# Attention pipeline: interleaving of the row-max score matmuls with the score matmuls on the tensor engine, and a finer split of the low-part subtractions on the vector engine with their semaphore counts

A Trainium2 kernel in raw Bass, reviewed for correctness before it was run.

## The reference

~~~python
import numpy as np
import jax
import jax.numpy as jnp
def _softmax(x, axis=-1):
    return jax.nn.softmax(x, axis=axis)
def _gelu(x):
    return jax.nn.gelu(x, approximate=True)
def _silu(x):
    return jax.nn.silu(x)
def _sigmoid(x):
    return jax.nn.sigmoid(x)
def _layernorm(x, axis=-1, eps=1e-05):
    m = jnp.mean(x, axis=axis, keepdims=True)
    v = jnp.var(x, axis=axis, keepdims=True)
    return (x - m) / jnp.sqrt(v + eps)
def _scatter_add(tgt, idx, src, axis=0):
    return tgt.at[idx].add(src)
def _segment_sum(src, seg, n):
    return jax.ops.segment_sum(src, seg, n)
kernel_name = 'mk_recurrent_d1_jaxref_r8_d548a4'
def setup_inputs(seed: int=0):
    np.random.seed(seed)
    _w = jnp.asarray
    def _L0_attn_setup():
        import jax, jax.numpy as jnp
        import numpy as np
        import math
        INPUT_WIDTH = 128
        KEY_WIDTH = 64
        VALUE_WIDTH = 64
        NUM_HEADS = 16
        key = jax.random.key(seed)
        k_x, k_q, k_k, k_v, k_p = jax.random.split(key, 5)
        n, s = (2, 256)
        scale = 1.0 / math.sqrt(INPUT_WIDTH)
        X = jax.random.normal(k_x, (n, s, INPUT_WIDTH), dtype=jnp.float32)
        Wq = jax.random.uniform(k_q, (INPUT_WIDTH, NUM_HEADS * KEY_WIDTH), jnp.float32, -scale, scale)
        Wk = jax.random.uniform(k_k, (INPUT_WIDTH, NUM_HEADS * KEY_WIDTH), jnp.float32, -scale, scale)
        Wv = jax.random.uniform(k_v, (INPUT_WIDTH, NUM_HEADS * VALUE_WIDTH), jnp.float32, -scale, scale)
        p_scale = 1.0 / math.sqrt(NUM_HEADS * VALUE_WIDTH)
        Wpost = jax.random.uniform(k_p, (NUM_HEADS * VALUE_WIDTH, INPUT_WIDTH), jnp.float32, -p_scale, p_scale)
        return {'X': X, 'Wq': Wq, 'Wk': Wk, 'Wv': Wv, 'Wpost': Wpost}
    _L0_attn_in = _L0_attn_setup()
    def _L0_ffn_setup():
        import jax, jax.numpy as jnp
        import numpy as np
        BLOCK_SIZE = 32
        FP6_E2M3_MAX = 7.5
        def _build_fp6_e2m3_grid():
            vals = set()
            for bits in range(64):
                s = bits >> 5 & 1
                e = bits >> 3 & 3
                m = bits & 7
                v = m / 8.0 if e == 0 else (1.0 + m / 8.0) * 2.0 ** (e - 1)
                vals.add(-v if s else v)
            return np.array(sorted(vals), dtype=np.float32)
        _GRID = jnp.asarray(_build_fp6_e2m3_grid())
        def _nearest_on_grid(x, grid):
            idx = jnp.clip(jnp.searchsorted(grid, x), 0, grid.shape[0] - 1)
            idx_lo = jnp.maximum(idx - 1, 0)
            v_hi = grid[idx]
            v_lo = grid[idx_lo]
            return jnp.where(jnp.abs(x - v_lo) <= jnp.abs(x - v_hi), v_lo, v_hi)
        def _mx_quantize(t, eps=1e-30):
            rows, K = t.shape
            blocks = t.reshape(rows, K // BLOCK_SIZE, BLOCK_SIZE)
            scales = jnp.maximum(jnp.max(jnp.abs(blocks), axis=-1) / FP6_E2M3_MAX, eps)
            q = _nearest_on_grid(blocks / scales[..., None], _GRID)
            return (q, scales)
        key = jax.random.key(seed)
        k1, k2, k3 = jax.random.split(key, 3)
        x = jax.random.normal(k1, (8, 1024, 128), dtype=jnp.float32)
        weight = jax.random.normal(k2, (128, 128), dtype=jnp.float32) * 0.02
        bias = jax.random.normal(k3, (128,), dtype=jnp.float32) * 0.02
        return {'x': x, 'weight': weight, 'bias': bias}
    _L0_ffn_in = _L0_ffn_setup()
    _d = {'L0_attn_X': _L0_attn_in['X'], 'L0_attn_Wq': _L0_attn_in['Wq'], 'L0_attn_Wk': _L0_attn_in['Wk'], 'L0_attn_Wv': _L0_attn_in['Wv'], 'L0_attn_Wpost': _L0_attn_in['Wpost'], 'L0_ffn_weight': _L0_ffn_in['weight'], 'L0_ffn_bias': _L0_ffn_in['bias']}
    _x0 = _d['L0_attn_X']
    _d['L0_attn_X'] = jax.random.normal(jax.random.fold_in(jax.random.key(seed), 1), (4, 1024, 128), dtype=_x0.dtype)
    del _x0
    return _d
def reference(L0_attn_X, L0_attn_Wq, L0_attn_Wk, L0_attn_Wv, L0_attn_Wpost, L0_ffn_weight, L0_ffn_bias):
    def _L0_attn_ref(X, Wq, Wk, Wv, Wpost):
        import jax, jax.numpy as jnp
        import numpy as np
        import math
        INPUT_WIDTH = 128
        KEY_WIDTH = 64
        VALUE_WIDTH = 64
        NUM_HEADS = 16
        n, s, _ = X.shape
        Q = (X @ Wq).reshape(n, s, NUM_HEADS, KEY_WIDTH)
        K = (X @ Wk).reshape(n, s, NUM_HEADS, KEY_WIDTH)
        V = (X @ Wv).reshape(n, s, NUM_HEADS, VALUE_WIDTH)
        inv_sqrt_d = 1.0 / math.sqrt(KEY_WIDTH)
        raw_attn = jnp.einsum('bshe,bthe->bsth', Q, K * inv_sqrt_d)
        attn = jax.nn.softmax(raw_attn, axis=2)
        A = jnp.einsum('bsth,bthe->bshe', attn, V).reshape(n, s, NUM_HEADS * VALUE_WIDTH)
        A = jax.nn.gelu(A, approximate=False)
        P = A @ Wpost
        return X + P
    def _L0_ffn_ref(x, weight, bias):
        import jax, jax.numpy as jnp
        import numpy as np
        BLOCK_SIZE = 32
        FP6_E2M3_MAX = 7.5
        def _build_fp6_e2m3_grid():
            vals = set()
            for bits in range(64):
                s = bits >> 5 & 1
                e = bits >> 3 & 3
                m = bits & 7
                v = m / 8.0 if e == 0 else (1.0 + m / 8.0) * 2.0 ** (e - 1)
                vals.add(-v if s else v)
            return np.array(sorted(vals), dtype=np.float32)
        _GRID = jnp.asarray(_build_fp6_e2m3_grid())
        def _nearest_on_grid(x, grid):
            idx = jnp.clip(jnp.searchsorted(grid, x), 0, grid.shape[0] - 1)
            idx_lo = jnp.maximum(idx - 1, 0)
            v_hi = grid[idx]
            v_lo = grid[idx_lo]
            return jnp.where(jnp.abs(x - v_lo) <= jnp.abs(x - v_hi), v_lo, v_hi)
        def _mx_quantize(t, eps=1e-30):
            rows, K = t.shape
            blocks = t.reshape(rows, K // BLOCK_SIZE, BLOCK_SIZE)
            scales = jnp.maximum(jnp.max(jnp.abs(blocks), axis=-1) / FP6_E2M3_MAX, eps)
            q = _nearest_on_grid(blocks / scales[..., None], _GRID)
            return (q, scales)
        batch_shape = x.shape[:-1]
        in_features = x.shape[-1]
        x2 = x.astype(jnp.float32).reshape(-1, in_features)
        w2 = weight.astype(jnp.float32)
        xq, xs = _mx_quantize(x2)
        wq, ws = _mx_quantize(w2)
        xd = (xq * xs[..., None]).reshape(x2.shape)
        wd = (wq * ws[..., None]).reshape(w2.shape)
        out = xd @ wd.T + bias
        return out.reshape(*batch_shape, -1)
    x = L0_attn_X
    xn = _layernorm(x, axis=-1)
    s = _L0_attn_ref(xn, L0_attn_Wq, L0_attn_Wk, L0_attn_Wv, L0_attn_Wpost)
    g = _silu(_L0_ffn_ref(xn, L0_ffn_weight, L0_ffn_bias))
    x = x + s * g
    return x
_drawn_inputs = setup_inputs
def setup_inputs(seed=0):
    import zlib
    import numpy as np
    out = dict(_drawn_inputs(seed))
    spreads = {}
    factors = {'L0_attn_Wq': 8.0,
     'L0_attn_Wk': 8.0,
     'L0_attn_Wv': 8.0,
     'L0_attn_Wpost': 8.0,
     'L0_ffn_bias': 5.649}
    for name, (base, spread) in spreads.items():
        noise = np.random.default_rng([zlib.crc32(name.encode()), seed]).standard_normal(out[name].shape)
        drawn = base * np.exp(spread * noise) if base else spread * noise
        out[name] = jnp.asarray(drawn.astype(out[name].dtype))
    for name, factor in factors.items():
        out[name] = (out[name] * factor).astype(out[name].dtype)
    return out
~~~

## The kernel before

This version passed the check below.

~~~python
from contextlib import ExitStack
import concourse.bass as bass
from concourse import mybir
def gated_attention_kernel(nc, x, wq, wk, wv, wpost, ffn_w, ffn_b, ident_in, eye8_in, out):
    F32, F32R = mybir.dt.float32, mybir.dt.float32r
    ALU, ACT, AX = mybir.AluOpType, mybir.ActivationFunctionType, mybir.AxisListType
    P = 128
    B, S, D = x.shape
    HD = wq.shape[1]
    DH = 64
    HP = HD // (2 * DH)
    NP = B * HP
    NT = B * S // P
    KT = S // P
    HALF = 512
    LN_EPS, Q_EPS, Q_MAX, QB = 1e-5, 1e-30, 7.5, 32
    xn_d = nc.dram_tensor("xn_scratch", (NT, P, D), F32, kind="Internal").ap()
    gate_d = nc.dram_tensor("gate_scratch", (NT, P, D), F32, kind="Internal").ap()
    xT_d = nc.dram_tensor("xT_scratch", (B, P, S), F32, kind="Internal").ap()
    att_d = nc.dram_tensor("att_scratch", (NP, P, S), F32, kind="Internal").ap()
    x_t = x.rearrange("b (t p) d -> p (b t) d", p=P)
    out_t = out.rearrange("b (t p) d -> p (b t) d", p=P)
    xn_t = xn_d.rearrange("t p d -> p t d")
    gate_t = gate_d.rearrange("t p d -> p t d")
    with ExitStack() as ctx:
        sb = lambda n, s, d=F32: ctx.enter_context(nc.sbuf_tensor(n, s, d))
        sem = lambda n: ctx.enter_context(nc.semaphore(n))
        X = sb("X", [P, NT, D])
        Y = sb("Y", [P, NT + 1, D])
        T1 = sb("T1", [P, NT + 1, D])
        T2 = sb("T2", [P, NT + 1, D])
        T3 = sb("T3", [P, NT + 1, D])
        xT = sb("xT", [P, NT * D])
        dT = sb("dT", [P, (NT + 1) * D])
        ident = sb("ident", [P, P])
        bias = sb("bias", [P, D])
        st = sb("st", [P, 6, NT])
        bmax = sb("bmax", [P, (NT + 1) * D // QB])
        brec = sb("brec", [P, (NT + 1) * D // QB])
        ps = ctx.enter_context(nc.psum_tensor("ps", [P, 8, HALF], F32))
        x_loaded, w_loaded, c_loaded = sem("x_loaded"), sem("w_loaded"), sem("c_loaded")
        dve_step = sem("dve_step")
        var_ready, root_ready = sem("var_ready"), sem("root_ready")
        xn_ready, quant_ready = sem("xn_ready"), sem("quant_ready")
        bank_filled, bank_read = sem("bank_filled"), sem("bank_read")
        gate_pre, gate_ready = sem("gate_pre"), sem("gate_ready")
        saved = sem("saved")
        NG = (NT + 3) // 4
        block = ctx.enter_context(nc.Block())
        @block.sync
        def _(sp):
            sp.dma_start(X[:, :, :], x_t).then_inc(x_loaded, 16)
            sp.dma_start(Y[:, NT, :], ffn_w).then_inc(w_loaded, 16)
            sp.dma_start(ident[:, :], ident_in).then_inc(c_loaded, 16)
            sp.dma_start(bias[:, :], ffn_b.rearrange("(a d) -> a d", a=1).broadcast_to([P, D])).then_inc(c_loaded, 16)
            sp.wait_ge(xn_ready, 1)
            sp.dma_start(xn_t, Y[:, 0:NT, :]).then_inc(saved, 16)
            sp.wait_ge(bank_read, NG)
            sp.dma_start(xT_d.rearrange("b p s -> p b s"),
                         xT[:, :].rearrange("p (b s) -> p b s", b=B)).then_inc(saved, 16)
            sp.wait_ge(gate_ready, NG)
            sp.dma_start(gate_t, T1[:, 0:NT, :]).then_inc(saved, 16)
            sp.wait_ge(saved, 48)
        @block.vector
        def _(dve):
            n_steps = [0]
            def chained(ins):
                n_steps[0] += 1
                ins.then_inc(dve_step, 1)
                dve.wait_ge(dve_step, n_steps[0])
            v = nc.vector
            Xc, Sq = T1[:, 0:NT, :], T2[:, 0:NT, :]
            mean, var, root, r, t = (st[:, k, :] for k in range(5))
            wide = lambda a: a.unsqueeze(2).broadcast_to([P, NT, D])
            dve.wait_ge(x_loaded, 16)
            chained(v.tensor_reduce(mean, X[:, :, :], AX.X, ALU.add))
            chained(v.tensor_scalar(mean, mean, 1.0 / D, None, ALU.mult))
            chained(v.tensor_tensor(Xc, X[:, :, :], wide(mean), ALU.subtract))
            chained(v.tensor_tensor(Sq, Xc, Xc, ALU.mult))
            chained(v.tensor_reduce(var, Sq, AX.X, ALU.add))
            v.tensor_scalar(var, var, 1.0 / D, LN_EPS, ALU.mult, ALU.add).then_inc(var_ready, 1)
            dve.wait_ge(root_ready, 1)
            chained(v.reciprocal(r, root))
            chained(v.tensor_tensor(t, r, r, ALU.mult))
            chained(v.tensor_tensor(t, t, var, ALU.mult))
            chained(v.tensor_scalar(t, t, -0.5, 1.5, ALU.mult, ALU.add))
            chained(v.tensor_tensor(r, r, t, ALU.mult))
            v.tensor_tensor(Y[:, 0:NT, :], Xc, wide(r), ALU.mult).then_inc(xn_ready, 1)
            dve.wait_ge(xn_ready, 1)
            for g in range(NG):
                dve.wait_ge(bank_filled, g + 1)
                v.tensor_copy(xT[:, g * HALF:(g + 1) * HALF], ps[:, g % 8, :]).then_inc(bank_read, 1)
            NBk = (NT + 1) * D // QB
            bl = lambda a: a.rearrange("p t (c q) -> p (t c) q", q=QB)
            sc = bmax[:, :].unsqueeze(2).broadcast_to([P, NBk, QB])
            q, s_, c = bl(T1[:, :, :]), bl(T2[:, :, :]), bl(T3[:, :, :])
            dve.wait_ge(w_loaded, 16)
            chained(v.tensor_reduce(bmax[:, :], bl(Y[:, :, :]), AX.X, ALU.max, apply_absolute_value=True))
            chained(v.tensor_scalar(bmax[:, :], bmax[:, :], 1.0 / Q_MAX, Q_EPS, ALU.mult, ALU.max))
            chained(v.reciprocal(brec[:, :], bmax[:, :]))
            chained(v.tensor_tensor(q, bl(Y[:, :, :]), brec[:, :].unsqueeze(2).broadcast_to([P, NBk, QB]), ALU.mult))
            chained(v.tensor_tensor(c, q, q, ALU.mult))
            chained(v.tensor_scalar(s_, c, 4.0, None, ALU.is_ge))
            chained(v.tensor_scalar(c, c, 16.0, 2.0, ALU.is_ge, ALU.mult))
            chained(v.tensor_tensor(s_, c, s_, ALU.add))
            chained(v.tensor_scalar(s_, s_, 1.0, 0.0625, ALU.add, ALU.mult))
            BIG = 1.5 * 2.0 ** 24
            chained(v.scalar_tensor_tensor(c, s_, BIG, q, ALU.mult, ALU.add))
            chained(v.scalar_tensor_tensor(c, s_, -BIG, c, ALU.mult, ALU.add))
            chained(v.tensor_tensor(q, q, c, ALU.subtract))
            chained(v.tensor_tensor(q, q, s_, ALU.add))
            chained(v.scalar_tensor_tensor(q, q, 0.0, s_, ALU.is_le, ALU.mult))
            chained(v.scalar_tensor_tensor(c, q, -2.0, c, ALU.mult, ALU.add))
            v.tensor_tensor(c, c, sc, ALU.mult).then_inc(quant_ready, 1)
            for g in range(NG + 1):
                dve.wait_ge(bank_filled, NG + g + 1)
                n = D if g == 0 else HALF
                at = NT * D if g == 0 else (g - 1) * HALF
                v.tensor_copy(dT[:, at:at + n], ps[:, (NG + g) % 8, 0:n]).then_inc(bank_read, 1)
            for g in range(NG):
                dve.wait_ge(c_loaded, 32)
                dve.wait_ge(bank_filled, 2 * NG + 1 + g + 1)
                v.tensor_tensor(T2[:, 4 * g:4 * g + 4, :],
                                ps[:, (2 * NG + 1 + g) % 8, :].rearrange("p (t d) -> p t d", d=D),
                                bias[:, :].unsqueeze(1).broadcast_to([P, 4, D]), ALU.add).then_inc(gate_pre, 1)
        @block.scalar
        def _(act):
            act.wait_ge(var_ready, 1)
            nc.scalar.activation(st[:, 2, :], st[:, 1, :], ACT.Sqrt).then_inc(root_ready, 1)
            for g in range(NG):
                act.wait_ge(gate_pre, g + 1)
                nc.scalar.activation(T1[:, 4 * g:4 * g + 4, :], T2[:, 4 * g:4 * g + 4, :], ACT.Silu).then_inc(gate_ready, 1)
        @block.tensor
        def _(pe):
            pe.wait_ge(c_loaded, 32)
            pe.wait_ge(xn_ready, 1)
            for g in range(NG):
                if g >= 8:
                    pe.wait_ge(bank_read, g - 7)
                for k in range(4):
                    last = nc.tensor.transpose(ps[:, g % 8, k * D:(k + 1) * D], Y[:, 4 * g + k, :], ident[:, :])
                last.then_inc(bank_filled, 1)
            pe.wait_ge(quant_ready, 1)
            for g in range(NG + 1):
                pe.wait_ge(bank_read, NG + g - 7)
                for k in range(1 if g == 0 else 4):
                    tile = NT if g == 0 else 4 * (g - 1) + k
                    last = nc.tensor.transpose(ps[:, (NG + g) % 8, k * D:(k + 1) * D], T3[:, tile, :], ident[:, :])
                last.then_inc(bank_filled, 1)
            for g in range(NG):
                pe.wait_ge(bank_read, max(2 * NG + 1 + g - 7, NG + 1 + g + 1))
                u = 2 * NG + 1 + g
                for k in range(4):
                    tile = 4 * g + k
                    last = nc.tensor.matmul(ps[:, u % 8, k * D:(k + 1) * D], dT[:, tile * D:(tile + 1) * D],
                                            dT[:, NT * D:(NT + 1) * D], start=True, stop=True)
                last.then_inc(bank_filled, 1)
    FULL = []
    for j in range(KT):
        FULL.append(("max", 0, j))
        FULL += {1: ["den"], 2: ["q"], 4: ["k"], 6: ["v"]}.get(j, [])
        FULL.append(("max", 1, j))
    FULL += [("turn", 0), ("turn", 1)]
    FIRST = ["q0", "k0", "v0", "q1", "k1"] + [("max", h, k) for k in range(KT) for h in (0, 1)] + [("turn", 0), ("turn", 1)]
    U = len(FULL)
    LAST2 = [u for u in FULL if u not in ("q", "k")]
    LAST1 = ["den"]
    def uses_before(n, use):
        if n is None:
            return FIRST.index(use)
        if type(n) is int and n == 0:
            return len(FIRST) + [u for u in FULL if u != "den"].index(use)
        base = len(FIRST) - 1
        if type(n) is not int or n < NP - 2:
            return n * U + (base + FULL.index(use))
        if n == NP - 2:
            return base + n * U + LAST2.index(use)
        if n == NP - 1:
            return base + (NP - 2) * U + len(LAST2) + LAST1.index(use)
        return base + (NP - 2) * U + len(LAST2) + len(LAST1)
    def pairs(eng, section):
        for n in (0, 1):
            section(n, n, 0)
        with eng.Fori(1, NP // 2 - 1) as i:
            for z in (0, 1):
                section(i * 2 + z, z, i)
        for n in (NP - 2, NP - 1):
            section(n, n % 2, NP // 2 - 1)
    with ExitStack() as ctx:
        sb = lambda n, s, d=F32: ctx.enter_context(nc.sbuf_tensor(n, s, d))
        sem = lambda n: ctx.enter_context(nc.semaphore(n))
        w_qk = [sb(f"w_qk{z}", [P, 2, P]) for z in (0, 1)]
        w_v = [sb(f"w_v{z}", [P, P]) for z in (0, 1)]
        xT = [sb(f"xTs{z}", [P, S]) for z in (0, 1)]
        q_hi = [[sb(f"q_hi{z}{h}", [P, S], F32R) for h in (0, 1)] for z in (0, 1)]
        k_hi = [sb(f"k_hi{z}", [P, S], F32R) for z in (0, 1)]
        q_lo, k_lo = sb("q_lo", [P, S], F32R), sb("k_lo", [P, S], F32R)
        q_hl = [[sb(f"q_hl{z}{h}", [P, S], F32R) for h in (0, 1)] for z in (0, 1)]
        q_hm = [[sb(f"q_hm{z}{h}", [P, S], F32R) for h in (0, 1)] for z in (0, 1)]
        k_hh = [[sb(f"k_hh{z}{h}", [P, S], F32R) for h in (0, 1)] for z in (0, 1)]
        k_l1 = [[sb(f"k_l1{z}{h}", [P, S], F32R) for h in (0, 1)] for z in (0, 1)]
        vals = [sb(f"vals{z}", [P, KT, P]) for z in (0, 1)]
        NPB = 4
        probs = [[sb(f"probs{h}{k}", [P, S]) for k in range(NPB)] for h in (0, 1)]
        psum_t = [sb(f"prob_sum{h}", [P, S]) for h in (0, 1)]
        raw = [sb(f"raw{z}", [P, S]) for z in (0, 1)]
        att = [sb(f"att{z}", [P, S]) for z in (0, 1)]
        inv = sb("inv_sum", [P, S])
        q_raw, k_raw = sb("q_raw", [P, S]), sb("k_raw", [P, S])
        maxes = [sb(f"maxes{h}", [P, KT]) for h in (0, 1)]
        ident = sb("ident2", [P, P])
        ones = sb("ones", [P, DH])
        neg_eye = sb("neg_eye", [KT, KT])
        work = ctx.enter_context(nc.psum_tensor("work", [P, S], F32))
        scores = [ctx.enter_context(nc.psum_tensor(f"scores{h}", [P, S], F32)) for h in (0, 1)]
        acc = ctx.enter_context(nc.psum_tensor("acc", [P, S], F32))
        consts_loaded, consts_set = sem("consts_loaded"), sem("consts_set")
        wqk_loaded = [sem(f"wqk_loaded{z}") for z in (0, 1)]
        wv_loaded = [sem(f"wv_loaded{z}") for z in (0, 1)]
        xT_loaded = [sem(f"xT_loaded{z}") for z in (0, 1)]
        stacked = [sem(f"stacked{z}") for z in (0, 1)]
        stored = [sem(f"stored{z}") for z in (0, 1)]
        work_filled, work_read = sem("work_filled"), sem("work_read")
        highs_ready, lows_ready = sem("highs_ready"), sem("lows_ready")
        scores_ready = [sem(f"scores_ready{h}") for h in (0, 1)]
        probs_ready = [sem(f"probs_ready{h}") for h in (0, 1)]
        probs_summed = [sem(f"probs_summed{h}") for h in (0, 1)]
        pv_done, acc_read = sem("pv_done"), sem("acc_read")
        inverted, normalised = sem("inverted"), sem("normalised")
        STACKS = 12
        own = [(0, DH), (DH, P)]
        other = [(DH, P), (0, DH)]
        block = ctx.enter_context(nc.Block())
        def above(eng, s, value):
            if type(value) is not int or value > 0:
                eng.wait_ge(s, value)
        @block.sync
        def _(sp):
            def load_w_qk(m, z):
                hp = m % HP
                sp.dma_start(w_qk[z][:, 0, :], wq[:, bass.ds(hp * P, P)]).then_inc(wqk_loaded[z], 16)
                sp.dma_start(w_qk[z][:, 1, :], wk[:, bass.ds(hp * P, P)]).then_inc(wqk_loaded[z], 16)
            def load_w_v_xT(m, z):
                hp = m % HP
                sp.dma_start(w_v[z][:, :], wv[:, bass.ds(hp * P, P)]).then_inc(wv_loaded[z], 16)
                sp.dma_start(xT[z][:, :], xT_d[bass.ds((m % NP) // HP, 1), :, :].rearrange("a p s -> (a p) s")).then_inc(xT_loaded[z], 16)
            def stack(z):
                for h in (0, 1):
                    (a, b), (c, d) = own[h], other[h]
                    for dst, src in ((q_hl[z][h][a:b, :], q_hi[z][h][a:b, :]), (q_hl[z][h][c:d, :], q_lo[a:b, :]),
                                     (k_hh[z][h][a:b, :], k_hi[z][a:b, :]), (k_hh[z][h][c:d, :], k_hi[z][a:b, :]),
                                     (q_hm[z][h][a:b, :], q_hi[z][h][a:b, :]), (k_l1[z][h][a:b, :], k_lo[a:b, :])):
                        sp.dma_start(dst.bitcast(F32), src.bitcast(F32)).then_inc(stacked[z], 16)
            sp.dma_start(ident[:, :], ident_in).then_inc(consts_loaded, 16)
            sp.dma_start(neg_eye[:, :], eye8_in).then_inc(consts_loaded, 16)
            for m in (0, 1):
                load_w_qk(m, m)
                load_w_v_xT(m, m)
            for m in (0, 1):
                sp.wait_ge(work_read, uses_before(None, f"k{m}") + 1)
                load_w_qk(m + 2, m)
                sp.wait_ge(highs_ready, 3 * m + 3)
                sp.wait_ge(lows_ready, 2 * m + 2)
                stack(m)
                if m == 0:
                    sp.wait_ge(work_read, uses_before(None, "v0") + 1)
                    load_w_v_xT(2, 0)
            def section(n, z, i):
                if type(n) is not int or n < NP - 4:
                    sp.wait_ge(work_read, uses_before(n, "k") + 1)
                    load_w_qk(n + 4, z)
                if type(n) is not int or n < NP - 3:
                    sp.wait_ge(work_read, uses_before(n, "v") + 1)
                    load_w_v_xT(n + 3, 1 - z)
                if type(n) is not int or n < NP - 2:
                    sp.wait_ge(highs_ready, n * 3 + 9)
                    sp.wait_ge(lows_ready, n * 2 + 6)
                    for h in (0, 1):
                        sp.wait_ge(scores_ready[h], n * KT + KT)
                    stack(z)
                if type(n) is not int or n > 0:
                    sp.wait_ge(normalised, n)
                    sp.dma_start(att_d[bass.ds(n - 1, 1), :, :].rearrange("a p s -> (a p) s"), att[1 - z][:, :]).then_inc(stored[1 - z], 16)
            pairs(sp, section)
            sp.wait_ge(normalised, NP)
            sp.dma_start(att_d[NP - 1, :, :], att[(NP - 1) % 2][:, :]).then_inc(stored[1], 16)
            for z in (0, 1):
                sp.wait_ge(stored[z], 16 * NP // 2)
            for z in (0, 1):
                sp.wait_ge(wqk_loaded[z], 32 * (NP // 2 + 1))
                sp.wait_ge(wv_loaded[z], 16 * (NP // 2 + 1 - z))
                sp.wait_ge(xT_loaded[z], 16 * (NP // 2 + 1 - z))
        @block.tensor
        def _(pe):
            mm = nc.tensor.matmul
            halves = (slice(0, HALF), slice(HALF, S))
            def fill(n, use):
                above(pe, work_read, uses_before(n, use))
            def project(n, use, m_round, zm, which):
                fill(n, use)
                pe.wait_ge(wqk_loaded[zm], m_round * 32 + 32)
                pe.wait_ge(xT_loaded[zm], m_round * 16 + 16)
                for hf in halves:
                    last = mm(work[:, hf], w_qk[zm][:, which, :], xT[zm][:, hf], start=True, stop=True)
                last.then_inc(work_filled, 1)
            def project_v(n, use, m_round, zm):
                fill(n, use)
                pe.wait_ge(wv_loaded[zm], m_round * 16 + 16)
                pe.wait_ge(xT_loaded[zm], m_round * 16 + 16)
                for t in range(KT):
                    last = mm(work[:, t * P:(t + 1) * P], xT[zm][:, t * P:(t + 1) * P], w_v[zm][:, :], start=True, stop=True)
                last.then_inc(work_filled, 1)
            def max_scores(n, h, k, zm):
                fill(n, ("max", h, k))
                for hf in halves:
                    last = mm(work[:, hf], q_hi[zm][h][:, k * P:(k + 1) * P], k_hi[zm][:, hf], start=True, stop=True)
                last.then_inc(work_filled, 1)
            def turn(n, h):
                fill(n, ("turn", h))
                mm(work[0:KT, 0:P], maxes[h][:, :], ident[:, :], start=True, stop=True).then_inc(work_filled, 1)
            def score_part(z, h, j, part):
                left, right = ((k_hh, q_hl), (k_l1, q_hm))[part]
                for hf in halves:
                    last = mm(scores[h][:, hf], left[z][h][:, j * P:(j + 1) * P], right[z][h][:, hf],
                              start=(part == 0), stop=(part == 1))
                return last
            def score(n, z, h, j):
                above(pe, probs_ready[h], n * KT + j)
                score_part(z, h, j, 0)
                score_part(z, h, j, 1).then_inc(scores_ready[h], 1)
            def first_scores(n, z):
                for h in (0, 1):
                    above(pe, probs_ready[h], n * KT)
                    score_part(z, h, 0, 0)
                next_use = "den" if type(n) is int and n == NP - 1 else ("max", 0, 0)
                pe.wait_ge(work_read, uses_before(n, next_use))
                for h in (0, 1):
                    score_part(z, h, 0, 1).then_inc(scores_ready[h], 1)
            def weigh(n, z, j, half):
                if half == 0:
                    for h in (0, 1):
                        pe.wait_ge(probs_ready[h], n * KT + j + 1)
                    if j == 0:
                        above(pe, acc_read, n)
                hf = halves[half]
                for h in (0, 1):
                    a, b = own[h]
                    last = mm(acc[a:b, hf], vals[z][:, j, a:b], probs[h][j % NPB][:, hf],
                              start=(j == 0), stop=(j == KT - 1), tile_position=(0, a))
                if half == 1:
                    last.then_inc(pv_done, 1)
            def sums(n):
                fill(n, "den")
                for h in (0, 1):
                    pe.wait_ge(probs_summed[h], n * (KT - 1))
                for hf in halves:
                    for h in (0, 1):
                        a, b = own[h]
                        last = mm(work[a:b, hf], ones[:, :], psum_t[h][:, hf], start=True, stop=True, tile_position=(0, a))
                last.then_inc(work_filled, 1)
            pe.wait_ge(consts_loaded, 32)
            pe.wait_ge(consts_set, 1)
            project(None, "q0", 0, 0, 0)
            project(None, "k0", 0, 0, 1)
            project_v(None, "v0", 0, 0)
            project(None, "q1", 0, 1, 0)
            project(None, "k1", 0, 1, 1)
            pe.wait_ge(highs_ready, 3)
            for k in range(KT):
                for h in (0, 1):
                    max_scores(None, h, k, 0)
            for h in (0, 1):
                turn(None, h)
            def section(n, z, i):
                is_int = type(n) is int
                ahead1 = not is_int or n < NP - 1
                ahead2 = not is_int or n < NP - 2
                pe.wait_ge(stacked[z], i * (16 * STACKS) + 16 * STACKS)
                first_scores(n, z)
                if ahead1:
                    pe.wait_ge(highs_ready, n * 3 + 6)
                    max_scores(n, 0, 0, 1 - z)
                    max_scores(n, 1, 0, 1 - z)
                for j in range(1, KT):
                    if ahead1:
                        max_scores(n, 0, j, 1 - z)
                    score(n, z, 0, j)
                    weigh(n, z, j - 1, 0)
                    if j == 1 and (not is_int or n > 0):
                        sums(n)
                    if ahead2 and j == 2:
                        project(n, "q", i + 1, z, 0)
                    if ahead2 and j == 4:
                        project(n, "k", i + 1, z, 1)
                    if ahead1 and j == 6:
                        project_v(n, "v", i + z, 1 - z)
                    score(n, z, 1, j)
                    if ahead1:
                        max_scores(n, 1, j, 1 - z)
                    weigh(n, z, j - 1, 1)
                weigh(n, z, KT - 1, 0)
                if ahead1:
                    turn(n, 0)
                weigh(n, z, KT - 1, 1)
                if ahead1:
                    turn(n, 1)
            pairs(pe, section)
            sums(NP)
        @block.scalar
        def _(act):
            sa = nc.scalar
            def project_out(n, use, dst, lows):
                act.wait_ge(work_filled, uses_before(n, use) + 1)
                above(act, lows_ready, lows)
                sa.copy(dst[:, :], work[:, :]).then_inc(work_read, 1)
                act.wait_ge(work_read, uses_before(n, use) + 1)
            def split_q(n, use, rounds, zm, lows):
                project_out(n, use, q_raw, lows)
                above(act, stacked[zm], rounds * (16 * STACKS))
                for h in (0, 1):
                    a, b = own[h]
                    sa.copy(q_hi[zm][h][a:b, :], q_raw[a:b, :]).then_inc(highs_ready, 1)
            def split_k(n, use, zm, lows):
                project_out(n, use, k_raw, lows)
                sa.copy(k_hi[zm][:, :], k_raw[:, :]).then_inc(highs_ready, 1)
            def copy_v(n, use, zm):
                act.wait_ge(work_filled, uses_before(n, use) + 1)
                sa.copy(vals[zm][:, :, :].rearrange("p t e -> p (t e)"), work[:, :]).then_inc(work_read, 1)
            def copy_sums(n):
                act.wait_ge(work_filled, uses_before(n, "den") + 1)
                above(act, normalised, n - 1)
                sa.copy(inv[:, :], work[:, :]).then_inc(work_read, 1)
            for m in (0, 1):
                split_q(None, f"q{m}", 0, m, 2 * m - 1)
                split_k(None, f"k{m}", m, 2 * m)
                if m == 0:
                    copy_v(None, "v0", 0)
            def exps(n, z, h, j):
                act.wait_ge(scores_ready[h], n * KT + j + 1)
                above(act, pv_done, n * KT + (j - NPB + 1))
                if j >= NPB:
                    above(act, probs_summed[h], n * (KT - 1) + max(1, j - NPB))
                else:
                    above(act, probs_summed[h], n * (KT - 1) + (j + KT - NPB - (KT - 1)))
                sa.activation(probs[h][j % NPB][:, :], scores[h][:, :], ACT.Exp, scale=DH ** -0.5).then_inc(probs_ready[h], 1)
            def copy_acc(n, z, i):
                act.wait_ge(pv_done, n * KT + KT)
                above(act, normalised, n - 1)
                sa.copy(raw[z][:, :], acc[:, :]).then_inc(acc_read, 1)
            def section(n, z, i):
                is_int = type(n) is int
                ahead1 = not is_int or n < NP - 1
                ahead2 = not is_int or n < NP - 2
                for j in range(KT):
                    exps(n, z, 0, j)
                    if j == 1 and (not is_int or n > 0):
                        copy_sums(n)
                    if ahead2 and j == 2:
                        split_q(n, "q", i + 1, z, n * 2 + 3)
                    if ahead2 and j == 4:
                        split_k(n, "k", z, n * 2 + 4)
                    if ahead1 and j == 6:
                        copy_v(n, "v", 1 - z)
                    exps(n, z, 1, j)
                copy_acc(n, z, i)
            pairs(act, section)
            copy_sums(NP)
        @block.gpsimd
        def _(pool):
            pool.wait_ge(consts_set, 1)
            def section(n, z, i):
                for j in range(1, KT):
                    for h in (0, 1):
                        pool.wait_ge(probs_ready[h], n * KT + j + 1)
                        if j == 1 and (type(n) is not int or n > 0):
                            pool.wait_ge(work_filled, uses_before(n, "den") + 1)
                        if j > 1:
                            pool.wait_ge(probs_summed[h], n * (KT - 1) + (j - 1))
                        first = probs[h][0][:, :] if j == 1 else psum_t[h][:, :]
                        nc.gpsimd.tensor_tensor(psum_t[h][:, :], first, probs[h][j % NPB][:, :], ALU.add).then_inc(probs_summed[h], 1)
            pairs(pool, section)
        @block.vector
        def _(dve):
            v = nc.vector
            def low(n_highs, dst, raw_in, his, z_other, rounds_other):
                dve.wait_ge(highs_ready, n_highs)
                above(dve, stacked[z_other], rounds_other * (16 * STACKS))
                for hi, (a, b) in his:
                    last = v.tensor_tensor(dst[a:b, :], raw_in[a:b, :], hi[a:b, :], ALU.subtract)
                last.then_inc(lows_ready, 1)
            def maxima(n, h, k):
                dve.wait_ge(work_filled, uses_before(n, ("max", h, k)) + 1)
                v.tensor_reduce(maxes[h][:, k:k + 1], work[:, :], AX.X, ALU.max).then_inc(work_read, 1)
            def max_rows(n, h, zm):
                dve.wait_ge(work_filled, uses_before(n, ("turn", h)) + 1)
                r = other[h][0]
                v.tensor_tensor(q_hm[zm][h][r:r + KT, :].rearrange("r (k p) -> r k p", k=KT),
                                work[0:KT, 0:P].unsqueeze(1).broadcast_to([KT, KT, P]),
                                neg_eye[:, :].unsqueeze(2).broadcast_to([KT, KT, P]), ALU.mult).then_inc(work_read, 1)
            def invert(n, k):
                if k == 0:
                    dve.wait_ge(work_read, uses_before(n, "den") + 1)
                c = slice(k * P, (k + 1) * P)
                v.reciprocal(inv[:, c], inv[:, c]).then_inc(inverted, 1)
            def normalise(n, z1, stores_before):
                dve.wait_ge(inverted, n * KT)
                dve.wait_ge(acc_read, n)
                above(dve, stored[z1], stores_before * 16)
                v.tensor_tensor(att[z1][:, :], raw[z1][:, :], inv[:, :], ALU.mult).then_inc(normalised, 1)
            v.memset(ones[:, :], 1.0)
            for z in (0, 1):
                for h in (0, 1):
                    c, d = other[h]
                    v.memset(q_hi[z][h][c:d, :].bitcast(F32), 0.0)
                    v.memset(q_hm[z][h][c:d, :].bitcast(F32), 0.0)
                    last = v.memset(k_l1[z][h][c:d, :].bitcast(F32), 1.0)
            last.then_inc(consts_set, 1)
            dve.wait_ge(consts_set, 1)
            dve.wait_ge(consts_loaded, 32)
            def low_q(n_highs, zm, zo, ro):
                low(n_highs, q_lo, q_raw, [(q_hi[zm][h], own[h]) for h in (0, 1)], zo, ro)
            def low_k(n_highs, zm, zo, ro):
                low(n_highs, k_lo, k_raw, [(k_hi[zm], (0, P))], zo, ro)
            low_q(2, 0, 1, 0)
            low_k(3, 0, 1, 0)
            low_q(5, 1, 0, 1)
            low_k(6, 1, 0, 1)
            for k in range(KT):
                for h in (0, 1):
                    maxima(None, h, k)
            for h in (0, 1):
                max_rows(None, h, 0)
            def section(n, z, i):
                is_int = type(n) is int
                ahead1 = not is_int or n < NP - 1
                ahead2 = not is_int or n < NP - 2
                prior = not is_int or n > 0
                if ahead1:
                    maxima(n, 0, 0)
                    maxima(n, 1, 0)
                part = 0
                for j in range(1, KT):
                    if ahead1:
                        maxima(n, 0, j)
                        maxima(n, 1, j)
                    for k in range({1: 0, 3: 2, 5: 2}.get(j, 1) if prior else 0):
                        invert(n, part)
                        part += 1
                    if ahead2 and j == 3:
                        low_q(n * 3 + 8, z, 1 - z, i + 1 + z)
                    if ahead2 and j == 5:
                        low_k(n * 3 + 9, z, 1 - z, i + 1 + z)
                if ahead1:
                    for h in (0, 1):
                        max_rows(n, h, 1 - z)
                if prior:
                    normalise(n, 1 - z, i - 1 + z)
            pairs(dve, section)
            for k in range(KT):
                invert(NP, k)
            normalise(NP, (NP - 1) % 2, NP // 2 - 1)
    with ExitStack() as ctx:
        sb = lambda n, s, d=F32: ctx.enter_context(nc.sbuf_tensor(n, s, d))
        sem = lambda n: ctx.enter_context(nc.semaphore(n))
        TC = HALF // P
        NC = NT // TC
        CPB = S // HALF
        att = [sb(f"att_in{z}", [P, HP, HALF]) for z in (0, 1)]
        gel = [sb(f"gelu{z}", [P, HP, HALF]) for z in (0, 1)]
        wp = sb("wp", [P, HP, D])
        xs, xns, gs, os = ([sb(f"{n}{z}", [P, TC, D]) for z in (0, 1)] for n in ("x_in", "xn_in", "gate_in", "res"))
        pp = [ctx.enter_context(nc.psum_tensor(f"post{z}", [P, HALF], F32)) for z in (0, 1)]
        wp_loaded = sem("wp_loaded")
        att_loaded = [sem(f"att_loaded{z}") for z in (0, 1)]
        rest_loaded = [sem(f"rest_loaded{z}") for z in (0, 1)]
        gelu_done, post_done, result_done = sem("gelu_done"), sem("post_done"), sem("result_done")
        res_step = sem("res_step")
        written = [sem(f"written{z}") for z in (0, 1)]
        block = ctx.enter_context(nc.Block())
        def chunks(eng, body):
            for c in (0, 1):
                body(c, c, 0)
            with eng.Fori(1, NC // 2) as i:
                for z in (0, 1):
                    body(i * 2 + z, z, i)
        @block.sync
        def _(sp):
            sp.dma_start(wp[:, :, :], wpost.rearrange("(h p) d -> p h d", p=P)).then_inc(wp_loaded, 16)
            def body(c, z, i):
                if type(c) is not int:
                    sp.wait_ge(gelu_done, c * 2 - 2)
                sp.dma_start(att[z][:, :, :],
                             att_d[bass.ds(i * HP, HP), :, z * HALF:(z + 1) * HALF].rearrange("h p s -> p h s")).then_inc(att_loaded[z], 16)
                if type(c) is not int:
                    sp.wait_ge(result_done, c - 1)
                for dst, src in ((xs, x_t), (xns, xn_t), (gs, gate_t)):
                    sp.dma_start(dst[z][:, :, :], src[:, bass.ds(c * TC, TC), :]).then_inc(rest_loaded[z], 16)
            chunks(sp, body)
        @block.scalar
        def _(act):
            def body(c, z, i):
                act.wait_ge(att_loaded[z], i * 16 + 16)
                if type(c) is not int:
                    act.wait_ge(post_done, c - 1)
                for k in (0, 1):
                    hs = slice(k * HP // 2, (k + 1) * HP // 2)
                    nc.scalar.activation(gel[z][:, hs, :], att[z][:, hs, :], ACT.Gelu).then_inc(gelu_done, 1)
            chunks(act, body)
        @block.tensor
        def _(pe):
            pe.wait_ge(wp_loaded, 16)
            def body(c, z, i):
                pe.wait_ge(gelu_done, c * 2 + 2)
                if type(c) is not int:
                    pe.wait_ge(result_done, c - 1)
                for t in range(TC):
                    for h in range(HP):
                        last = nc.tensor.matmul(pp[z][:, t * D:(t + 1) * D], gel[z][:, h, t * P:(t + 1) * P], wp[:, h, :],
                                                start=(h == 0), stop=(h == HP - 1))
                last.then_inc(post_done, 1)
            chunks(pe, body)
        @block.vector
        def _(dve):
            v = nc.vector
            def body(c, z, i):
                dve.wait_ge(post_done, c + 1)
                dve.wait_ge(rest_loaded[z], i * 48 + 48)
                if type(c) is not int:
                    dve.wait_ge(written[z], i * 16)
                o = os[z][:, :, :]
                v.tensor_tensor(o, pp[z][:, :].rearrange("p (t d) -> p t d", d=D), xns[z][:, :, :], ALU.add).then_inc(res_step, 1)
                dve.wait_ge(res_step, c * 2 + 1)
                v.tensor_tensor(o, o, gs[z][:, :, :], ALU.mult).then_inc(res_step, 1)
                dve.wait_ge(res_step, c * 2 + 2)
                v.tensor_tensor(o, o, xs[z][:, :, :], ALU.add).then_inc(result_done, 1)
            chunks(dve, body)
        @block.gpsimd
        def _(pool):
            def body(c, z, i):
                pool.wait_ge(result_done, c + 1)
                pool.dma_start(out_t[:, bass.ds(c * TC, TC), :], os[z][:, :, :]).then_inc(written[z], 16)
            chunks(pool, body)
            for z in (0, 1):
                pool.wait_ge(written[z], 16 * NC // 2)
_INS = ["L0_attn_X", "L0_attn_Wq", "L0_attn_Wk", "L0_attn_Wv", "L0_attn_Wpost", "L0_ffn_weight", "L0_ffn_bias"]
def kernel(**inputs):
    import numpy as np
    import concourse.bacc as bacc
    from concourse.bass_utils import run_bass_kernel_spmd
    nc = bacc.Bacc("TRN2", target_bir_lowering=False, num_devices=1)
    arrays, args = {}, []
    def add(name, a):
        arrays[name] = a
        args.append(nc.dram_tensor(name, a.shape, mybir.dt.from_np(a.dtype), kind="ExternalInput").ap())
    for name in _INS:
        add(f"in_{name}", np.ascontiguousarray(inputs[name]))
    add("identity", np.eye(128, dtype=np.float32))
    add("neg_identity", -np.eye(8, dtype=np.float32))
    out = nc.dram_tensor("out_dram", inputs["L0_attn_X"].shape, mybir.dt.float32, kind="ExternalOutput").ap()
    gated_attention_kernel(nc, *args, out)
    r = run_bass_kernel_spmd(nc, [arrays], core_ids=[0])
    return r.results[0]["out_dram"]
~~~

## The change

The change smooths the per-pair attention loop. The tensor engine issues head 1's row-max matmul for the next pair closer to where the shared `work` buffer is free: before `score(n, z, 1, j)` in steps where `work` carries no projection, value or denominator, and after it otherwise. The vector engine's low-part subtraction for Q, one instruction per head, is spread over steps 3 and 4, and the one for K moves to step 6, so that no single step delays the maxima. `lows_ready` now counts three increments per pair instead of two, and its waiters are rescaled.

~~~diff
--- before.py
+++ after.py
@@ -259,9 +259,9 @@
             for m in (0, 1):
                 sp.wait_ge(work_read, uses_before(None, f"k{m}") + 1)
                 load_w_qk(m + 2, m)
                 sp.wait_ge(highs_ready, 3 * m + 3)
-                sp.wait_ge(lows_ready, 2 * m + 2)
+                sp.wait_ge(lows_ready, 3 * m + 3)
                 stack(m)
                 if m == 0:
                     sp.wait_ge(work_read, uses_before(None, "v0") + 1)
                     load_w_v_xT(2, 0)
@@ -273,9 +273,9 @@
                     sp.wait_ge(work_read, uses_before(n, "v") + 1)
                     load_w_v_xT(n + 3, 1 - z)
                 if type(n) is not int or n < NP - 2:
                     sp.wait_ge(highs_ready, n * 3 + 9)
-                    sp.wait_ge(lows_ready, n * 2 + 6)
+                    sp.wait_ge(lows_ready, n * 3 + 9)
                     for h in (0, 1):
                         sp.wait_ge(scores_ready[h], n * KT + KT)
                     stack(z)
                 if type(n) is not int or n > 0:
@@ -327,16 +327,20 @@
             def score(n, z, h, j):
                 above(pe, probs_ready[h], n * KT + j)
                 score_part(z, h, j, 0)
                 score_part(z, h, j, 1).then_inc(scores_ready[h], 1)
-            def first_scores(n, z):
+            def first_scores(n, z, ahead1):
                 for h in (0, 1):
                     above(pe, probs_ready[h], n * KT)
                     score_part(z, h, 0, 0)
                 next_use = "den" if type(n) is int and n == NP - 1 else ("max", 0, 0)
                 pe.wait_ge(work_read, uses_before(n, next_use))
+                if ahead1:
+                    pe.wait_ge(highs_ready, n * 3 + 6)
                 for h in (0, 1):
                     score_part(z, h, 0, 1).then_inc(scores_ready[h], 1)
+                    if ahead1:
+                        max_scores(n, h, 0, 1 - z)
             def weigh(n, z, j, half):
                 if half == 0:
                     for h in (0, 1):
                         pe.wait_ge(probs_ready[h], n * KT + j + 1)
@@ -375,13 +379,9 @@
                 is_int = type(n) is int
                 ahead1 = not is_int or n < NP - 1
                 ahead2 = not is_int or n < NP - 2
                 pe.wait_ge(stacked[z], i * (16 * STACKS) + 16 * STACKS)
-                first_scores(n, z)
-                if ahead1:
-                    pe.wait_ge(highs_ready, n * 3 + 6)
-                    max_scores(n, 0, 0, 1 - z)
-                    max_scores(n, 1, 0, 1 - z)
+                first_scores(n, z, ahead1)
                 for j in range(1, KT):
                     if ahead1:
                         max_scores(n, 0, j, 1 - z)
                     score(n, z, 0, j)
@@ -393,10 +393,13 @@
                     if ahead2 and j == 4:
                         project(n, "k", i + 1, z, 1)
                     if ahead1 and j == 6:
                         project_v(n, "v", i + z, 1 - z)
+                    soon = j in (1, 2, 4, 6)
+                    if ahead1 and not soon:
+                        max_scores(n, 1, j, 1 - z)
                     score(n, z, 1, j)
-                    if ahead1:
+                    if ahead1 and soon:
                         max_scores(n, 1, j, 1 - z)
                     weigh(n, z, j - 1, 1)
                 weigh(n, z, KT - 1, 0)
                 if ahead1:
@@ -430,10 +433,10 @@
                 act.wait_ge(work_filled, uses_before(n, "den") + 1)
                 above(act, normalised, n - 1)
                 sa.copy(inv[:, :], work[:, :]).then_inc(work_read, 1)
             for m in (0, 1):
-                split_q(None, f"q{m}", 0, m, 2 * m - 1)
-                split_k(None, f"k{m}", m, 2 * m)
+                split_q(None, f"q{m}", 0, m, 3 * m - 1)
+                split_k(None, f"k{m}", m, 3 * m)
                 if m == 0:
                     copy_v(None, "v0", 0)
             def exps(n, z, h, j):
                 act.wait_ge(scores_ready[h], n * KT + j + 1)
@@ -455,11 +458,11 @@
                     exps(n, z, 0, j)
                     if j == 1 and (not is_int or n > 0):
                         copy_sums(n)
                     if ahead2 and j == 2:
-                        split_q(n, "q", i + 1, z, n * 2 + 3)
+                        split_q(n, "q", i + 1, z, n * 3 + 5)
                     if ahead2 and j == 4:
-                        split_k(n, "k", z, n * 2 + 4)
+                        split_k(n, "k", z, n * 3 + 6)
                     if ahead1 and j == 6:
                         copy_v(n, "v", 1 - z)
                     exps(n, z, 1, j)
                 copy_acc(n, z, i)
@@ -485,10 +488,9 @@
             def low(n_highs, dst, raw_in, his, z_other, rounds_other):
                 dve.wait_ge(highs_ready, n_highs)
                 above(dve, stacked[z_other], rounds_other * (16 * STACKS))
                 for hi, (a, b) in his:
-                    last = v.tensor_tensor(dst[a:b, :], raw_in[a:b, :], hi[a:b, :], ALU.subtract)
-                last.then_inc(lows_ready, 1)
+                    v.tensor_tensor(dst[a:b, :], raw_in[a:b, :], hi[a:b, :], ALU.subtract).then_inc(lows_ready, 1)
             def maxima(n, h, k):
                 dve.wait_ge(work_filled, uses_before(n, ("max", h, k)) + 1)
                 v.tensor_reduce(maxes[h][:, k:k + 1], work[:, :], AX.X, ALU.max).then_inc(work_read, 1)
             def max_rows(n, h, zm):
@@ -516,10 +518,10 @@
                     last = v.memset(k_l1[z][h][c:d, :].bitcast(F32), 1.0)
             last.then_inc(consts_set, 1)
             dve.wait_ge(consts_set, 1)
             dve.wait_ge(consts_loaded, 32)
-            def low_q(n_highs, zm, zo, ro):
-                low(n_highs, q_lo, q_raw, [(q_hi[zm][h], own[h]) for h in (0, 1)], zo, ro)
+            def low_q(n_highs, zm, zo, ro, heads=(0, 1)):
+                low(n_highs, q_lo, q_raw, [(q_hi[zm][h], own[h]) for h in heads], zo, ro)
             def low_k(n_highs, zm, zo, ro):
                 low(n_highs, k_lo, k_raw, [(k_hi[zm], (0, P))], zo, ro)
             low_q(2, 0, 1, 0)
             low_k(3, 0, 1, 0)
@@ -545,11 +547,11 @@
                         maxima(n, 1, j)
                     for k in range({1: 0, 3: 2, 5: 2}.get(j, 1) if prior else 0):
                         invert(n, part)
                         part += 1
-                    if ahead2 and j == 3:
-                        low_q(n * 3 + 8, z, 1 - z, i + 1 + z)
-                    if ahead2 and j == 5:
+                    if ahead2 and j in (3, 4):
+                        low_q(n * 3 + 8, z, 1 - z, i + 1 + z, heads=(j - 3,))
+                    if ahead2 and j == 6:
                         low_k(n * 3 + 9, z, 1 - z, i + 1 + z)
                 if ahead1:
                     for h in (0, 1):
                         max_rows(n, h, 1 - z)
~~~

## The check

The check is the build for the chip, then a run in the instruction-level simulator with its race detector on. The run must end, and the outputs must be finite and agree with the reference within bounds. The ways it can end:

A. it passes
B. a data race: two accesses to the same memory (SBUF, PSUM or DRAM) that nothing orders, a PSUM bank conflict among them
C. a semaphore race: a wait that different increments can meet, or an increment or clear that is not ordered with a wait and can change what the wait sees
D. deadlock or hang: instructions wait on each other for ever, whether the build finds the cycle, the simulator stops, or the run times out
E. NaN or inf turns up in an output or on the way
F. wrong values: finite, but they differ from the reference by more than the check allows
G. a read of memory that was never written or still holds another tile's data, or an access out of bounds
H. the build refuses the kernel: no space, an operand or instruction that the hardware rules do not allow, or a check of the builder such as low-precision accumulation
I. the chip stops the program with an error

## The review, before the run

Sizes: B=4, S=1024, HP=8, NP=32, KT=8. Only the middle block changes.

**`lows_ready` counts (highest risk).** `low` now increments once per entry of `his`. `low_q` with both heads gives 2 and `low_k` gives 1, so each pair m gives 3.
- In the prologue, SP waits `3 * m + 3`, which is 3 then 6. DVE produces 2, 3, 5, 6.
- In section n, pair n+2 is complete at 3(n+2)+3 = 3n+9, which is SP's new value.
- ACT may overwrite `q_raw` for pair m once both heads of m-1 are subtracted: 3(m-1)+2 = 3m-1. That is `3 * m - 1` in the prologue and `n * 3 + 5` for m=n+2.
- `k_raw` needs 3m, that is `3 * m` and `n * 3 + 6`.
- No waiter keeps the old factor of 2. Only DVE increments this semaphore, in order.

**Split `low_q`.** `heads=(j - 3,)` gives head 0 at j=3 and head 1 at j=4, so both halves of `q_lo` are written.
- Each call waits `n * 3 + 8`, both `q_hi` copies of pair n+2.
- Each call also waits `stacked[1 - z]` at i+1+z rounds, so pair n+1's stack DMAs have finished reading `q_lo`.
- `low_k` at j=6 has the same guard and waits 3n+9.
- `q_raw` stays live across j=3 and 4. Its next writer is `split_q` in section n+1, which waits 3n+8, the count after head 1.
- Both SBUF inputs of each subtraction start in the same quadrant (0 or 64).

**Order of `work` uses.** `FULL` is max(0,j), special, max(1,j), with specials at j=1,2,4,6. These are exactly the `soon` steps. PE still emits max 0, special, max 1 in every step, whichever side of `score(…, 1, j)` the last falls on. Every fill waits its own `uses_before`, and DVE and ACT consume in that order. NP-2 (no q, k) and NP-1 (`den` only) still match `LAST2` and `LAST1`.

**`first_scores`.** The wait for `("max", 0, 0)` covers all `max_rows` writes to `q_hm[z]` before part 1. Highs 3n+6 are pair n+1's, produced in section n-1 or the prologue, so ACT does not need this section's scores first. max(1,0) follows both `scores_ready` increments. The `scores[1]` group stays open across a `work` matmul, but the tensors occupy separate banks; `acc` already stays open in the same way.

**Deadlock (least trusted place: `if ahead1 and not soon: max_scores(n, 1, j, 1 - z)` ahead of score 1).** For j=3, 5, 7, PE now holds back `score(1, j)` until DVE has read max(0,j).
- j=3: DVE must pass `invert(n, 0)`, which needs ACT's `copy_sums` at j=1.
- j=5: DVE must pass low_q (ACT `split_q`, j=2) and max(1,4). The latter needs ACT `split_k`, which comes after `exps(0,4)` and before `exps(1,4)`. PE issued `score(0,4)` and the k projection earlier.
- j=7: DVE must pass low_k (ACT j=4) and max(1,6), which needs `copy_v` after `exps(0,6)`. Again PE's part is earlier.
- The `stacked[1 - z]` waits are met by SP's section n-1 (for n=0 by the prologue), which needs section n-1 `work_read` counts, scores, highs and lows.
- In the prologue, DVE's `low_q(5, 1, 0, 1)` needs stack 0, which needs lows 3, already given.

No wait points at a later event.

**Other buffers.**
- `q_hi[z]` and `k_hi[z]` are overwritten after stack n, after lows of n+1, and after PE's maxima for pair n (through `work_filled`).
- `maxes` is overwritten only after a later max matmul has filled `work`, so after the in-order turn matmul that read it.
- `scores[h]` is refilled only after `probs_ready[h]`; moving a max matmul does not touch this.
- `stack(z)` still waits for all 8 scores of both heads before replacing the stacked operands.
- No new memory, shape or dtype appears. The arithmetic is unchanged, and the first and third blocks are untouched.

Chances: A 94, B 2, C 1, D 2, E 0, F 1, G 0, H 0, I 0.
Forecast: A.

## The result

The version passed the check.

## Which parts matter

Each of these was run through the same check:

- the change without its part at lines 263 to 263 (from `sp.wait_ge(lows_ready, 2 * m + 2)`) of the kernel before: failed with a data race ("RaceCondition: Single-core race (core 0) / READ(k_lo) without proper synchronization with prior op WRITE(k_lo) which is DVE instruction #69, but this READ is only synchronized with DVE instructions through #68. The current op is SDMA packets on HWDGE queue of SP (qSPDynamicHW) engines 0,1,2,3,4,5,6,7,8,9,10,11,12,13,14,15 (#24 on engine 0). / Prior Instruction I-2981 : DVE TensorTensor wait:S[highs_ready]>=3 out=[dt.float32r@k_lo_set:[[1024, 128], [1, 1024]]] in=[dt.float32@k_raw_set:[[1024, 128], [1, 1024]], dt.float32r@k_hi0_set:[[1024, 128], [1, 1024]")

## Why

The version passed. Three things changed: the unit in which `lows_ready` counts, the steps at which the vector engine runs the low-part subtractions, and the place of some `work` fills in the tensor engine's order.

**SP's first stack.** `low` now increments once per subtraction, so pair 0 gives 1 (Q head 0), 2 (Q head 1) and 3 (K). `stack(0)` reads `q_lo` and `k_lo`, so it needs 3, and `sp.wait_ge(lows_ready, 3 * m + 3)` asks for 3.

The run with the old line decides this place. `2 * m + 2` is met at 2, when both Q halves are done and K is not. The tool reports a READ of `k_lo` ordered with DVE only "through #68", against a write by DVE #69 that waits `highs_ready>=3`. In the prologue that write is `low_k(3, 0, 1, 0)`.

No other wait covers it. `highs_ready` at 3 comes from ACT, whose prologue `split_q` and `split_k` for pair 0 need no low. For m=1 the new line asks for 6. The old line would ask for 4, which is only Q head 0 of pair 1.

**The other `lows_ready` waits.**
- SP in section n stacks pair n+2, complete at 3(n+2)+3, which is `n * 3 + 9`.
- ACT may refill `q_raw` after both Q heads of pair n+1, at `n * 3 + 5`.
- ACT may refill `k_raw` after K of pair n+1, at `n * 3 + 6`.
- The prologue forms `3 * m - 1` and `3 * m` follow the same rule.

A forgotten factor of 2 in any of these would ask for too little. Whether it would also have raced was not run. In section n, SP also waits for all eight scores of both heads. `score(n, z, 1, 7)` now follows a fill that waits for DVE's read of max(0,7), and DVE issues that read after `low_k`. That chain may hide a weak count there.

**Split `low_q`.** Heads 0 and 1 run at j=3 and j=4, and `low_k` runs at j=6. DVE therefore still increments in the order Q, Q, K. Each call keeps its `stacked[1 - z]` wait, so `q_lo` and `k_lo` are not overwritten while pair n+1's stack reads them. Moving `low_k` ahead of head 1 would keep the totals but make a `lows_ready` of 3n+8, which `split_q` in section n+1 waits for, stand for the wrong work (not run).

**Order of `work`.** `uses_before` numbers the fills as max 0, special use, max 1. Special uses come at j=1, 2, 4 and 6, the same steps as `soon`. In both branches `max_scores(n, 1, j, 1 - z)` stays after the special use, so every count still names the right fill. Placing it before the special use, with `uses_before` unchanged, would make its `fill` wait for the read of a special fill that PE had not yet issued, which by reading is a deadlock (not run).

**Progress.** At j=3, 5 and 7, PE now issues max(1,j) before `score(n, z, 1, j)`, so it waits until DVE has read max(0,j). Before that read, DVE needs ACT's `copy_sums`, `split_q`, `split_k` or `copy_v`. ACT issues each of these after `exps(n, z, 0, ...)` of an earlier step, and PE issued that step's head-0 score and special fill earlier still. The `highs_ready` wait of 3n+6, moved from `section` into `first_scores`, concerns pair n+1, whose splits lie in section n-1 or the prologue.

**Not settled.** The one run with a part left out proves only the prologue SP line necessary. The remaining recounts and the reordering rest on the pass and on reading. Nothing shown measures whether the change is faster.

## On a chip

The pass does not give the chip's time for the new interleaving, and nothing shown measures it. Accuracy on silicon also stays open: the Trainium skill's page "ScalarE: Activation LUTs" measures `exp` up to 165 ULP off on trn2 for inputs in [1,2), and nothing shown tells how closely the simulator models that.

## The review in hindsight

The review was right. The deciding step was recounting `lows_ready` under the new unit and comparing every waiter: "SP waits `3 * m + 3`, which is 3 then 6. DVE produces 2, 3, 5, 6." The run with the old prologue line confirms that count, because at 2 only the Q halves are done and `k_lo` is still to be written.

The review called these counts the highest risk, then gave "least trusted place" to the hoisted max matmul. The run shown gives direct evidence for the prologue wait and none against the hoist. The review also did not separate waits that stand alone from waits that others may back up. The prologue line has only waits on ACT's increments (`work_read` and `highs_ready`) beside it, while the section line has the `scores_ready` waits as well. Saying so would have pointed at the line that the run proved necessary. The deadlock trace by steps j=3, 5 and 7 agrees with the run ending.

## What to carry to other kernels

When a step that incremented a semaphore once comes to increment it once per piece, recompute every wait on that semaphore as the cumulative count after the exact write or read it must follow, in prologue and loop alike. Here the run that left one prologue wait in the old unit failed with a data race on `k_lo`, although both halves of pair 0's `q_lo` were already covered. Look first at the waits that no other wait backs up.
